# A change to a kernel

A Trainium2 kernel in Tile for eight cores. Each change is traced through the code before it is run; then its result is given, and at the end why.

## The inputs

From the reference program:

~~~python
kernel_name = 'mk_adj_ffn_d2_adj_r2_a0d0bd'
~~~

The reference program's inputs, by name, type and shape, before any split over the cores:

~~~text
x: bfloat16 [5000, 128]
adj: bfloat16 [5000, 5000]
L0_gnn_h0: bfloat16 [5000, 128]
L0_gnn_y: bfloat16 [5000, 16]
L0_ffn_Wr: bfloat16 [128, 8]
L0_ffn_W1s: bfloat16 [128, 512]
L0_ffn_b1s: bfloat16 [512]
L0_ffn_W2s: bfloat16 [512, 128]
L0_ffn_b2s: bfloat16 [128]
L0_ffn_W1p: bfloat16 [8, 128, 512]
L0_ffn_b1p: bfloat16 [8, 512]
L0_ffn_W2p: bfloat16 [8, 512, 128]
L0_ffn_b2p: bfloat16 [8, 128]
L1_gnn_weight: bfloat16 [257, 128]
L1_gnn_bias: bfloat16 [128]
L1_ffn_gate_w: bfloat16 [128, 8]
L1_ffn_gate_b: bfloat16 [8]
L1_ffn_W1: bfloat16 [8, 128, 256]
L1_ffn_b1: bfloat16 [8, 256]
L1_ffn_W2: bfloat16 [8, 256, 128]
L1_ffn_b2: bfloat16 [8, 128]
~~~

## The kernel

This version passes the check below. Lines that stand in the diff are not repeated here, as marked.

~~~python
import concourse.bass as bass
from concourse import mybir
from concourse.masks import make_identity
ACT = mybir.ActivationFunctionType
ALU = mybir.AluOpType
AX = mybir.AxisListType
BF = mybir.dt.bfloat16
F32 = mybir.dt.float32
U32 = mybir.dt.uint32
HF = mybir.dt.float16
P = 125
T = 5
R = 8
NT = P * T
D = 128
FS = 512
# ... lines 17 to 23 stand in the diff
        "x": (X, None),
        "L0_gnn_h0": (X, None),
        "L0_ffn_W1s": (None, X),
        "L0_ffn_b1s": (X,),
        "L0_ffn_W1p": (X, None, None),
        "L0_ffn_b1p": (X, None),
        "L1_ffn_W1": (X, None, None),
        "L1_ffn_b1": (X, None),
    }
def kernel(tc, ins, outs):
    nc = tc.nc
    out = outs[0]
    adj = ins["adj"]
    y = ins["L0_gnn_y"]
    C = y.shape[1]
    PS = bass.MemoryType.PSUM
    with tc.tile_pool(name="c", bufs=1) as cp, \
         tc.tile_pool(name="w", bufs=2) as wp, \
         tc.tile_pool(name="ps", bufs=2, space=PS) as pp:
        def sb(shape, dt, name, tag=None):
            return cp.tile(shape, dt, name=name, tag=tag or name)
# ... lines 45 to 72 stand in the diff
        nc.vector.tensor_copy(ident16[:], ident[:])
        ident32 = sb([128, 128], F32, "ident32")
        nc.vector.tensor_copy(ident32[:], ident[:])
        rowsel = sb([128, 8], F32, "rowsel")
        nc.vector.tensor_reduce(rowsel[:], ident.rearrange("p (s c) -> p s c", c=16), AX.X, ALU.add)
        zero = sb([128, 512], BF, "zero")
        nc.gpsimd.memset(zero[:], 0.0)
        ones1 = sb([1, P], BF, "ones1")
        nc.vector.memset(ones1[:], 1.0)
        onec = sb([P, 1], BF, "onec")
        nc.vector.memset(onec[:], 1.0)
        cen = sb([128, 128], BF, "cen")
        nc.vector.tensor_scalar(cen[:], ident[:], -1.0 / D, None, ALU.add)
        onesr = sb([1, 128], BF, "onesr")
# ... lines 87 to 92 stand in the diff
        def ln_stats(src, k, nm):
            st = wp.tile([P, T, 6], F32, name="st" + nm, tag="st")
            mv = wp.tile([P, T, 2], F32, name="mv" + nm, tag="mv")
            for t in range(k):
                nc.vector.bn_stats(st[:, t, :], src[:, t, :])
                nc.vector.bn_aggr(mv[:, t, :], st[:, t, :])
            rs = wp.tile([P, T, 1], F32, name="rs" + nm, tag="rs")
            ve = wp.tile([P, T], F32, name="ve" + nm, tag="ve")
            nc.vector.tensor_scalar(ve[:, :k], mv[:, :k, 1], 1e-5, None, ALU.add)
            nc.gpsimd.tensor_tensor(rs[:, :k, 0], ve[:, :k], phalf[:, :k], ALU.pow)
            return mv, rs
# ... lines 104 to 141 stand in the diff
        for q in range(T):
            nc.tensor.transpose(yps[:, q, :P], ypo[:, q].rearrange("p a c -> p (a c)"), ident[:P, :P])
        yTo = sb([128, NT], BF, "yTo")
        nc.vector.tensor_copy(yTo.rearrange("c (t p) -> c t p", t=T), yps[:, :, :P])
# ... lines 146 to 226 stand in the diff
            n = k * P
            xT = wp.tile([128, 3 * P], HF, name="xT" + nm, tag="xT", bufs=2)
# ... lines 229 to 234 stand in the diff
            for t in range(k):
                nc.tensor.matmul(lps[:, t, :], xT[:, t * P:(t + 1) * P], wr32[:, layer * E:(layer + 1) * E],
                                 start=True, stop=(layer == 0))
                if layer == 1:
                    nc.tensor.matmul(lps[:, t, :], ones1[:], br[:], start=False, stop=True)
            lg = wp.tile([P, T, E], F32, name="lg" + nm, tag="lg")
            nc.vector.tensor_copy(lg[:, :k, :], lps[:, :k, :])
            mx = wp.tile([P, T, 8], F32, name="mx" + nm, tag="mx")
            ix = wp.tile([P, T, 8], U32, name="ix" + nm, tag="ix")
            for t in range(k):
                nc.vector.max(mx[:, t, :], lg[:, t, :])
                nc.vector.max_index(ix[:, t, :], mx[:, t, :], lg[:, t, :])
            ixf = wp.tile([P, T, 2], F32, name="ixf" + nm, tag="ixf")
            nc.vector.tensor_copy(ixf[:, :k, :], ix[:, :k, 0:2])
            g = wp.tile([P, T, E], F32, name="g" + nm, tag="g")
            o2 = wp.tile([P, T, E], F32, name="o2" + nm, tag="o2")
            io = iota8[:].unsqueeze(1).to_broadcast([P, k, E])
            nc.vector.tensor_tensor(g[:, :k, :], io, ixf[:, :k, 0:1].to_broadcast([P, k, E]), ALU.is_equal)
            nc.vector.tensor_tensor(o2[:, :k, :], io, ixf[:, :k, 1:2].to_broadcast([P, k, E]), ALU.is_equal)
            if layer == 0:
                w = wp.tile([P, T, 3], F32, name="w" + nm, tag="w")
                nc.vector.tensor_tensor(w[:, :k, 2], mx[:, :k, 0], mx[:, :k, 1], ALU.subtract)
                nc.scalar.activation(w[:, :k, 2], w[:, :k, 2], ACT.Tanh, scale=0.5)
                nc.vector.tensor_scalar(w[:, :k, 0], w[:, :k, 2], 0.5, 0.5, ALU.mult, ALU.add)
                nc.vector.tensor_scalar(w[:, :k, 1], w[:, :k, 2], -0.5, 0.5, ALU.mult, ALU.add)
                nc.vector.tensor_tensor(g[:, :k, :], g[:, :k, :], w[:, :k, 0:1].to_broadcast([P, k, E]), ALU.mult)
                nc.vector.tensor_tensor(o2[:, :k, :], o2[:, :k, :], w[:, :k, 1:2].to_broadcast([P, k, E]), ALU.mult)
                nc.vector.tensor_tensor(g[:, :k, :], g[:, :k, :], o2[:, :k, :], ALU.add)
            else:
                nc.vector.tensor_tensor(g[:, :k, :], g[:, :k, :], o2[:, :k, :], ALU.add)
                nc.vector.tensor_tensor(lg[:, :k, :], lg[:, :k, :], mx[:, :k, 0:1].to_broadcast([P, k, E]), ALU.subtract)
                nc.scalar.activation(lg[:, :k, :], lg[:, :k, :], ACT.Tanh, scale=0.5)
                nc.vector.tensor_scalar(o2[:, :k, :], lg[:, :k, :], -1.0, 1.0, ALU.mult, ALU.add)
                nc.vector.reciprocal(o2[:, :k, :], o2[:, :k, :])
                nc.vector.scalar_tensor_tensor(lg[:, :k, :], lg[:, :k, :], 1.0, o2[:, :k, :], ALU.add, ALU.mult)
                w = wp.tile([P, T, 3], F32, name="w" + nm, tag="w")
                nc.vector.tensor_reduce(w[:, :k, 0], lg[:, :k, :], AX.X, ALU.add)
                nc.vector.reciprocal(w[:, :k, 1], w[:, :k, 0])
                nc.vector.tensor_tensor(g[:, :k, :], g[:, :k, :], lg[:, :k, :], ALU.mult)
                nc.vector.tensor_tensor(g[:, :k, :], g[:, :k, :], w[:, :k, 1:2].to_broadcast([P, k, E]), ALU.mult)
            nb = E + 1 if layer == 0 else E
            gbf = wp.tile([P, T, E + 1], BF, name="gbf" + nm, tag="gbf")
            if layer == 0:
                nc.gpsimd.memset(gbf[:, :, E:E + 1], 1.0)
            nc.vector.tensor_copy(gbf[:, :k, :E], g[:, :k, :])
            gps = psA([E + 1, T, P + 3], BF, "gps" + nm)
            for t in range(k):
                nc.tensor.transpose(gps[:nb, t, :P], gbf[:, t, :nb], ident[:P, :P])
# ... lines 283 to 403 stand in the diff
~~~

## The check

Each version is built for the chip and then run in the instruction-level simulator with its race detector on. The run must end, and the outputs must be finite and agree with the reference within bounds. A version can fail by a data race, a semaphore race, a deadlock, NaN or inf, wrong values, a read of memory that it has not written, or a refusal by the build. The simulator fills memory that was never written with NaN and refuses most reads of bytes that still belong to an earlier tile. Tile gives a tile its slot at its first write; tiles of one tag take their slots in the order in which the code first writes them, while other ready work may be reordered; a deadlock over slots is found when the kernel is built. The race detector takes semaphore waits and drains, with what follows from them, as order. Queue order serves between TensorE's matmuls and transposes, except in the row-tile case below; on another engine it does not order a compute instruction's write after an earlier compute instruction's read, whatever the distance. It also counts as data races, when nothing orders them, two engines on one PSUM bank and 32-partition quadrant, reads included; two matmuls from different row tiles of one tiling mode into one bank and quadrant; and two Pool instructions in which different Q7 cores both read or both write the same 16 partitions, the cores being counted from each operand's start partition. A wait on an engine's compute instruction covers its earlier compute instructions. Most reads of SBUF or PSUM bytes last written under another tensor's name are refused, padding included.

## Change 1, to the kernel above

~~~diff
--- before.py
+++ after.py
@@ -17,7 +17,7 @@
 H1 = 256
 E = 8
 WC = FS + FS // R + H1
-GROUPS = ((0, 2), (2, 5))
+GROUPS = ((0, 3), (3, 5))
 def input_shard_spec():
     X = ("core_a", "core_b", "hbm")
     return {
@@ -45,28 +45,45 @@
         def psA(shape, dt, name):
             return pp.tile(shape, dt, name=name, tag="A")
         def psM(shape, dt, name):
-            return pp.tile(shape, dt, name=name, tag="M")
+            return pp.tile(shape, dt, name=name, tag="M", bufs=3)
+        NOSYNC = mybir.DependencyInfo(mybir.DependencyClass.NoSync, mybir.DependencyReason.DATA)
+        SYNC = mybir.DependencyInfo(mybir.DependencyClass.Sync, mybir.DependencyReason.DATA)
+        def after(inst, first, info=NOSYNC):
+            tc.add_manual_dep(inst.ins, first.ins.name, info, reason="issue order")
+        xj = sb([P, T, D], BF, "xj")
+        nc.sync.dma_start(out=xj[:], in_=ins["x"].rearrange("(t p) d -> p t d", t=T))
+        yl = sb([P, R * T, C], BF, "yl")
+        yv = y.rearrange("(k p) c -> p k c", p=P)
+        nc.sync.dma_start(out=yl[:, :16], in_=yv[:, :16])
         pid = nc.sync.partition_id()
         row0 = nc.sync.snap(pid * NT)
-        xo = sb([P, T, D], BF, "xo")
-        nc.sync.dma_start(out=xo[:], in_=ins["x"].rearrange("(t p) d -> p t d", t=T))
-        wq = sb([128, WC], BF, "wq")
-        nc.scalar.dma_start(out=wq[:, :FS], in_=ins["L0_ffn_W1p"][0])
-        nc.scalar.dma_start(out=wq[:, FS:FS + 64], in_=ins["L0_ffn_W1s"][:, :])
-        nc.scalar.dma_start(out=wq[:, FS + 64:], in_=ins["L1_ffn_W1"][0])
-        bq = sb([1, WC], BF, "bq")
-        nc.scalar.dma_start(out=bq[:, :FS], in_=ins["L0_ffn_b1p"][:, :])
-        nc.scalar.dma_start(out=bq[:, FS:FS + 64], in_=ins["L0_ffn_b1s"].rearrange("(o f) -> o f", o=1))
-        nc.scalar.dma_start(out=bq[:, FS + 64:], in_=ins["L1_ffn_b1"][:, :])
-        wr = sb([128, 2 * E], BF, "wr")
-        nc.scalar.dma_start(out=wr[:, :E], in_=ins["L0_ffn_Wr"][:, :])
-        nc.scalar.dma_start(out=wr[:, E:], in_=ins["L1_ffn_gate_w"][:, :])
-        br = sb([1, E], BF, "br")
-        nc.scalar.dma_start(out=br[:], in_=ins["L1_ffn_gate_b"].rearrange("(o f) -> o f", o=1))
-        yl = sb([P, R, T, C], BF, "yl")
-        nc.sync.dma_start(out=yl[:], in_=y.rearrange("(r t p) c -> p r t c", r=R, t=T))
         ylo = sb([P, T, C], BF, "ylo")
-        nc.sync.dma_start(out=ylo[:], in_=y[bass.ds(row0, NT), :].rearrange("(t p) c -> p t c", t=T))
+        for ta, tb in GROUPS:
+            nc.sync.dma_start(out=ylo[:, ta:tb], in_=y[bass.ds(row0 + ta * P, (tb - ta) * P), :]
+                              .rearrange("(p t) c -> p t c", t=tb - ta))
+        def load_rows(gi, r):
+            ta, tb = GROUPS[gi]
+            rc = wp.tile([P, 3, NT], BF, name="rc", tag="rc", bufs=8)
+            d = nc.sync.dma_start(out=rc[:, :tb - ta], in_=adj[bass.ds(row0 + ta * P, (tb - ta) * P), r * NT:(r + 1) * NT]
+                                  .rearrange("(p t) j -> p t j", t=tb - ta))
+            return rc, d
+        lead = [max(0, 256 - (tb - ta) * P) for ta, tb in GROUPS]
+        def load_cols(gi, r):
+            ta, tb = GROUPS[gi]
+            n = (tb - ta) * P + lead[gi]
+            bc = wp.tile([P, 3, NT], BF, name="bc", tag="rc", bufs=8)
+            bc = bc.rearrange("p a b -> p (a b)")[:, :T * n].rearrange("p (t i) -> p t i", t=T)
+            lo = ta * P - lead[gi]
+            d = nc.sync.dma_start(out=bc, in_=adj[r * NT:(r + 1) * NT, bass.ds(row0 + lo, n)]
+                                  .rearrange("(t p) i -> p t i", t=T))
+            return bc, d
+        queue = [("r", g, r) for g in range(len(GROUPS)) for r in range(R)] + [("c", g, r) for g in range(len(GROUPS)) for r in range(R)]
+        big = {}
+        def pump(upto):
+            while queue and len(big) < upto:
+                q = queue.pop(0)
+                big[q] = load_rows(*q[1:]) if q[0] == "r" else load_cols(*q[1:])
+        pump(2)
         ident = sb([128, 128], BF, "ident")
         make_identity(nc, ident[:])
         ident16 = sb([128, 128], HF, "ident16")
@@ -87,6 +104,8 @@
         nc.vector.memset(onesr[:], 1.0 / D)
         phalf = sb([P, T], F32, "phalf")
         nc.gpsimd.memset(phalf[:], -0.5)
+        gel = sb([1, P], BF, "gel")
+        nc.scalar.activation(gel[:], ones1[:], ACT.Gelu)
         iota8 = sb([P, E], F32, "iota8")
         nc.gpsimd.iota(iota8[:], pattern=[[1, E]], base=0, channel_multiplier=0,
                        allow_small_or_imprecise_dtypes=True)
@@ -104,38 +123,19 @@
         XA = D + 1
         xa0 = sb([P, T, XA], HF, "xa0")
         nc.gpsimd.memset(xa0[:, :, D:XA], 1.0)
-        mv, rs = ln_stats(xo, T, "0")
+        mv, rs = ln_stats(xj, T, "0")
         for t in range(T):
-            nc.vector.tensor_scalar(xa0[:, t, :D], xo[:, t, :], mv[:, t, 0:1], rs[:, t, 0:1],
+            xa_last = nc.vector.tensor_scalar(xa0[:, t, :D], xj[:, t, :], mv[:, t, 0:1], rs[:, t, 0:1],
                                     ALU.subtract, ALU.mult)
-        wps = psM([128, 1024], F32, "wps")
-        for a, b in ((0, 512), (512, WC)):
-            nc.tensor.matmul(wps[:, a:b], cen[:], wq[:, a:b], start=True, stop=False)
-            nc.tensor.matmul(wps[:, a:b], onesr[:], bq[:, a:b], start=False, stop=True)
-        wown = sb([128, WC], HF, "wown")
-        for a, b, c in ((0, FS, 4), (FS, FS + 64, 4), (FS + 64, WC, 2)):
-            nc.scalar.activation(wown[:, a:b].rearrange("d (c f) -> d c f", c=c),
-                                 wps[:, a:b].rearrange("d (f c) -> d c f", c=c), ACT.Copy)
-        wr32 = sb([128, 2 * E], F32, "wr32")
-        nc.vector.tensor_copy(wr32[:], wr[:])
-        wall = sb([128, R, WC], HF, "wall")
+        warm = psM([128, 512], F32, "warm")
+        for i in range(14):
+            nc.tensor.matmul(warm[:, :512], zero[:, :128], zero[:], start=True, stop=True)
         xall = sb([P, R, T * XA], HF, "xall", tag="xall")
-        with tc.collective(replica_groups=[list(range(R))], shared_outs=[wall[:], xall[:]], sems=2) as cc:
-            sx, sw = cc.sems
+        with tc.collective(replica_groups=[list(range(R))], shared_outs=[xall[:]], sems=1) as cc:
+            (sx,) = cc.sems
             nx = cc.remote_dma_broadcast_einops(xall[:], xa0.rearrange("p t d -> p (t d)"), remote_sem=sx,
                                                 repeat="R p f -> S p R f")
-            nw = cc.remote_dma_broadcast_einops(wall[:], wown[:], remote_sem=sw, repeat="R p f -> S p R f")
             cc.wait_inc(sx, nx, acquire=[xall[:]])
-            cc.wait_inc(sw, nw, acquire=[wall[:]])
-        wsh = sb([128, 4, R, FS // R // 4], HF, "wsh")
-        nc.gpsimd.tensor_copy(wsh[:], wall[:, :, FS:FS + 64].rearrange("d r (c f) -> d c r f", c=4))
-        wshf = wsh.rearrange("d c r f -> d (c r f)")
-        yT = sb([128, T, P], BF, "yT")
-        yps = psA([128, T, P + 3], BF, "yps")
-        for q in range(T):
-            nc.tensor.transpose(yps[:, q, :P], yl.rearrange("p r t c -> p (r t c)")[:, q * 128:(q + 1) * 128],
-                                ident[:P, :P])
-        nc.vector.tensor_copy(yT[:], yps[:, :, :P])
         ypo = sb([P, T, 8, C], BF, "ypo")
         nc.vector.tensor_copy(ypo[:], ylo[:].unsqueeze(2).to_broadcast([P, T, 8, C]))
         yps = psA([128, T, P + 3], BF, "yps")
@@ -146,81 +146,139 @@
         yr = sb([128, 8, NT], BF, "yr")
         for s8 in range(8):
             nc.vector.tensor_scalar(yr[:, s8, :], yTo[:], rowsel[:, s8:s8 + 1], None, ALU.mult)
+        yT = sb([128, T, P], BF, "yT")
+        def make_yT(a, b):
+            yps = psA([128, T, P + 3], BF, "yps")
+            for q in range(a, b):
+                nc.tensor.transpose(yps[:, q, :P], yl.rearrange("p k c -> p (k c)")[:, q * 128:(q + 1) * 128],
+                                    ident[:P, :P])
+            nc.scalar.activation(yT[:, a:b], yps[:, a:b, :P], ACT.Copy)
+        make_yT(0, 2)
+        def load_w1():
+            nc.sync.dma_start(out=wq[:, :FS], in_=ins["L0_ffn_W1p"][0])
+            nc.sync.dma_start(out=wq[:, FS:FS + 64], in_=ins["L0_ffn_W1s"][:, :])
+            nc.sync.dma_start(out=wq[:, FS + 64:], in_=ins["L1_ffn_W1"][0])
+            nc.sync.dma_start(out=bq[:, :FS], in_=ins["L0_ffn_b1p"][:, :])
+            nc.sync.dma_start(out=bq[:, FS:FS + 64], in_=ins["L0_ffn_b1s"].rearrange("(o f) -> o f", o=1))
+            nc.sync.dma_start(out=bq[:, FS + 64:], in_=ins["L1_ffn_b1"][:, :])
+            nc.sync.dma_start(out=wr[:, :E], in_=ins["L0_ffn_Wr"][:, :])
+            nc.sync.dma_start(out=wr[:, E:], in_=ins["L1_ffn_gate_w"][:, :])
+            nc.sync.dma_start(out=br[:], in_=ins["L1_ffn_gate_b"].rearrange("(o f) -> o f", o=1))
+        wq = sb([128, WC], BF, "wq")
+        bq = sb([1, WC], BF, "bq")
+        wr = sb([128, 2 * E], BF, "wr")
+        br = sb([1, E], BF, "br")
+        wown = sb([128, WC], HF, "wown")
+        wr32 = sb([128, 2 * E], F32, "wr32")
+        wall = sb([128, R, WC], HF, "wall")
+        wsh = sb([128, 4, R, FS // R // 4], HF, "wsh")
+        wshf = wsh.rearrange("d c r f -> d (c r f)")
+        def prepare_w1():
+            for lo, hi, parts in ((0, FS, ((0, FS, 4),)), (FS, WC, ((FS, FS + 64, 4), (FS + 64, WC, 2)))):
+                wps = psM([128, 512], F32, "wps")
+                nc.tensor.matmul(wps[:, :hi - lo], cen[:], wq[:, lo:hi], start=True, stop=False)
+                nc.tensor.matmul(wps[:, :hi - lo], onesr[:], bq[:, lo:hi], start=False, stop=True)
+                for a, b, c in parts:
+                    nc.scalar.activation(wown[:, a:b].rearrange("d (c f) -> d c f", c=c),
+                                         wps[:, a - lo:b - lo].rearrange("d (f c) -> d c f", c=c), ACT.Copy)
+            nc.vector.tensor_copy(wr32[:], wr[:])
+            with tc.collective(replica_groups=[list(range(R))], shared_outs=[wall[:]], sems=1) as cc:
+                (sw,) = cc.sems
+                nw = cc.remote_dma_broadcast_einops(wall[:], wown[:], remote_sem=sw, repeat="R p f -> S p R f")
+                cc.wait_inc(sw, nw, acquire=[wall[:]])
+            nc.gpsimd.tensor_copy(wsh[:], wall[:, :, FS:FS + 64].rearrange("d r (c f) -> d c r f", c=4))
+        w2p = sb([128, E, 4, D], BF, "w2p")
+        w2s = sb([128, 4, D], BF, "w2s")
+        b2 = sb([E + 1, D], BF, "b2")
+        v2 = sb([128, E, 2, D], BF, "v2")
+        b2b = sb([E, D], BF, "b2b")
+        gw = sb([128, 2, D], BF, "gw")
+        gwe = sb([P, D], BF, "gwe")
+        gb = sb([P, D], BF, "gb")
+        xo = sb([P, T, D], BF, "xo")
+        h0 = sb([P, T, D], BF, "h0")
+        x1 = sb([P, T, D], F32, "x1")
+        def load_w2():
+            for ta, tb in GROUPS:
+                for dst, src in ((xo, "x"), (h0, "L0_gnn_h0")):
+                    nc.sync.dma_start(out=dst[:, ta:tb], in_=ins[src][ta * P:tb * P, :]
+                                      .rearrange("(p t) d -> p t d", t=tb - ta))
+            nc.vector.scalar_tensor_tensor(x1[:], h0[:], 0.1, xo[:], ALU.mult, ALU.add)
+            nc.sync.dma_start(out=w2p[:], in_=ins["L0_ffn_W2p"].rearrange("e (f c) d -> f e c d", c=4))
+            nc.sync.dma_start(out=w2s[:], in_=ins["L0_ffn_W2s"].rearrange("(f c) d -> f c d", c=4))
+            nc.sync.dma_start(out=b2[:E, :], in_=ins["L0_ffn_b2p"][:, :])
+            nc.sync.dma_start(out=b2[E:E + 1, :], in_=ins["L0_ffn_b2s"].rearrange("(o f) -> o f", o=1))
+        def load_w3():
+            nc.sync.dma_start(out=gw[:], in_=ins["L1_gnn_weight"][0:256, :].rearrange("(a d) o -> d a o", a=2))
+            nc.sync.dma_start(out=gwe[:], in_=ins["L1_gnn_weight"][256:257, :].partition_broadcast(P))
+            nc.sync.dma_start(out=gb[:], in_=ins["L1_gnn_bias"].rearrange("(o f) -> o f", o=1).partition_broadcast(P))
+            nc.sync.dma_start(out=b2b[:], in_=ins["L1_ffn_b2"][:, :])
+            nc.sync.dma_start(out=v2[:], in_=ins["L1_ffn_W2"].rearrange("e (f c) d -> f e c d", c=2))
+        fillers = []
+        def fill(ns):
+            while ns > 0 and fillers:
+                try:
+                    ns -= next(fillers[0])
+                except StopIteration:
+                    fillers.pop(0)
+        def run(gen):
+            for gap in gen:
+                fill(gap)
+        def bank(gi, name):
+            tl = pp.tile([P, 512], F32, name=name, tag="S%d" % gi, bufs=1)
+            nc.tensor.matmul(tl[:], zero[:, :P], zero[:], start=True, stop=False, skip_group_check=True)
+            return tl
         at = sb([P, R * T, NT], BF, "at")
-        h0 = sb([P, T, D], BF, "h0")
-        nc.gpsimd.dma_start(out=h0[:], in_=ins["L0_gnn_h0"].rearrange("(t p) d -> p t d", t=T))
-        x1 = sb([P, T, D], F32, "x1")
-        nc.vector.scalar_tensor_tensor(x1[:], h0[:], 0.1, xo[:], ALU.mult, ALU.add)
-        S = pp.tile([P, 2, 512], F32, name="S", tag="S", bufs=1)
-        for b in range(2):
-            nc.tensor.matmul(S[:, b, :], zero[:, :P], zero[:], start=True, stop=False, skip_group_check=True)
-        nev = S[:, 1, 2 * XA:2 * XA + T]
-        Sv = [S[:, t // 3, (t % 3) * XA:(t % 3 + 1) * XA] for t in range(T)]
-        for r in range(R):
-            rc = wp.tile([P, T, NT], BF, name="rc", tag="rc", bufs=3)
-            nc.sync.dma_start(out=rc[:], in_=adj[bass.ds(row0, NT), r * NT:(r + 1) * NT]
-                              .rearrange("(t p) j -> p t j", t=T))
-            bc = wp.tile([P, T, NT], BF, name="bc", tag="bc", bufs=3)
-            nc.sync.dma_start(out=bc[:], in_=adj[r * NT:(r + 1) * NT, bass.ds(row0, NT)]
-                              .rearrange("(t p) i -> p t i", t=T))
-            for u in range(T):
-                k = r * T + u
-                aps = psA([P, T, P + 3], BF, "aps")
-                for t in range(T):
-                    nc.tensor.transpose(aps[:, t, :P], rc[:, t, u * P:(u + 1) * P], ident[:P, :P])
-                mps = psM([P, 1024], F32, "mps")
-                for a, b in ((0, 512), (512, NT)):
-                    nc.tensor.matmul(mps[:, a:b], yT[:, k // 8, :], yr[:, k % 8, a:b], start=True, stop=True)
-                nc.scalar.activation(at[:, k, :].rearrange("j (t p) -> j t p", t=T), aps[:, :, :P], ACT.Copy)
-                am = wp.tile([P, NT], BF, name="am", tag="am", bufs=4)
-                nc.vector.tensor_tensor(am[:], mps[:, :NT], at[:, k, :], ALU.mult)
-                for t in range(T):
-                    nc.tensor.matmul(Sv[t], am[:, t * P:(t + 1) * P], xall[:, r, u * XA:(u + 1) * XA],
-                                     start=False, stop=(k == R * T - 1), skip_group_check=True)
-                pr = wp.tile([P, NT], BF, name="pr", tag="pr", bufs=4)
-                eng = nc.vector if k % 3 == 2 else nc.gpsimd
-                eng.tensor_tensor(pr[:], at[:, k, :], bc[:, u, :], ALU.mult)
-                for t in range(T):
-                    nc.tensor.matmul(nev[:, t:t + 1], pr[:, t * P:(t + 1) * P], onec[:], start=False,
-                                     stop=(k == R * T - 1), skip_group_check=True)
-        w2p = sb([128, E, 4, D], BF, "w2p")
-        nc.gpsimd.dma_start(out=w2p[:], in_=ins["L0_ffn_W2p"].rearrange("e (f c) d -> f e c d", c=4))
-        w2s = sb([128, 4, D], BF, "w2s")
-        nc.gpsimd.dma_start(out=w2s[:], in_=ins["L0_ffn_W2s"].rearrange("(f c) d -> f c d", c=4))
-        b2 = sb([E + 1, D], BF, "b2")
-        nc.gpsimd.dma_start(out=b2[:E, :], in_=ins["L0_ffn_b2p"][:, :])
-        nc.gpsimd.dma_start(out=b2[E:E + 1, :], in_=ins["L0_ffn_b2s"].rearrange("(o f) -> o f", o=1))
-        v2 = sb([128, E, 2, D], BF, "v2")
-        nc.gpsimd.dma_start(out=v2[:], in_=ins["L1_ffn_W2"].rearrange("e (f c) d -> f e c d", c=2))
-        b2b = sb([E, D], BF, "b2b")
-        nc.gpsimd.dma_start(out=b2b[:], in_=ins["L1_ffn_b2"][:, :])
-        gw = sb([128, 2, D], BF, "gw")
-        nc.gpsimd.dma_start(out=gw[:], in_=ins["L1_gnn_weight"][0:256, :].rearrange("(a d) o -> d a o", a=2))
-        gwe = sb([P, D], BF, "gwe")
-        nc.gpsimd.dma_start(out=gwe[:], in_=ins["L1_gnn_weight"][256:257, :].partition_broadcast(P))
-        gb = sb([P, D], BF, "gb")
-        nc.gpsimd.dma_start(out=gb[:], in_=ins["L1_gnn_bias"].rearrange("(o f) -> o f", o=1).partition_broadcast(P))
-        rl = sb([P, T, 2], F32, "rl")
-        for b, (a, e) in enumerate(((0, 3), (3, 5))):
-            sv = S[:, b, :(e - a) * XA].rearrange("p (t d) -> p t d", d=XA)
-            nc.vector.tensor_scalar(rl[:, a:e, 0:1], sv[:, :, D:XA], 1e-12, None, ALU.max)
-        nc.vector.reciprocal(rl[:, :, 1], rl[:, :, 0])
-        nc.vector.tensor_scalar(rl[:, :, 1], rl[:, :, 1], 0.9, None, ALU.mult)
-        for t in range(T):
-            nc.vector.scalar_tensor_tensor(x1[:, t, :], Sv[t][:, :D], rl[:, t, 1:2], x1[:, t, :],
-                                           ALU.mult, ALU.add)
-        ne = sb([P, T], F32, "ne")
-        nc.vector.tensor_copy(ne[:], nev)
-        O = pp.tile([P, 2, 512], F32, name="O", tag="S", bufs=1)
-        for b in range(2):
-            nc.tensor.matmul(O[:, b, :], zero[:, :P], zero[:], start=True, stop=False, skip_group_check=True)
-        Ov = [O[:, t // 3, (t % 3) * D:(t % 3 + 1) * D] for t in range(T)]
+        Sb = {}
+        def phase1(gi, hooks):
+            ta, tb = GROUPS[gi]
+            k = tb - ta
+            n = k * P
+            kk = 512 // n
+            S = Sb[gi] = bank(gi, "S%d" % gi)
+            pend = []
+            def drain(keep):
+                while len(pend) > keep:
+                    js, am = pend.pop(0)
+                    for a, j in enumerate(js):
+                        for t in range(k):
+                            nc.tensor.matmul(S[:, t * XA:(t + 1) * XA], am[:, a * n + t * P:a * n + (t + 1) * P],
+                                             xall[:, j // T, (j % T) * XA:(j % T + 1) * XA],
+                                             start=False, stop=(j == R * T - 1), skip_group_check=True)
+            for i, j0 in enumerate(range(0, R * T, kk)):
+                js = list(range(j0, min(j0 + kk, R * T)))
+                if j0 in hooks:
+                    hooks[j0]()
+                pump(gi * R + j0 // T + 5)
+                aps = psA([P, kk * k, P + 3], BF, "aps")
+                for a, j in enumerate(js):
+                    rc = big[("r", gi, j // T)][0]
+                    u = j % T
+                    for t in range(k):
+                        nc.tensor.transpose(aps[:, a * k + t, :P], rc[:, t, u * P:(u + 1) * P], ident[:P, :P])
+                mps = psM([P, 512], F32, "mps")
+                for a, j in enumerate(js):
+                    nc.tensor.matmul(mps[:, a * n:(a + 1) * n], yT[:, j // 8, :], yr[:, j % 8, ta * P:tb * P],
+                                     start=True, stop=True, skip_group_check=True)
+                m = len(js)
+                dst = at[:, j0:j0 + m, ta * P:tb * P]
+                nc.scalar.activation(dst.rearrange("j a (t p) -> j a t p", p=P),
+                                     aps[:, :m * k, :P].rearrange("j (a t) p -> j a t p", t=k), ACT.Copy)
+                am = wp.tile([P, 512], BF, name="am", tag="am", bufs=10)
+                nc.vector.tensor_tensor(am[:, :m * n].rearrange("j (a i) -> j a i", i=n),
+                                        mps[:, :m * n].rearrange("j (a i) -> j a i", i=n), dst, ALU.mult)
+                pend.append((js, am))
+                drain(2 if gi or i >= 12 else 7)
+                yield m * k * 200
+            drain(0)
+            yield 100
         def normed_T(src, k, nm):
             mv, rs = ln_stats(src, k, nm)
-            xs = wp.tile([P, T, D], F32, name="xs" + nm, tag="xs")
+            xs = wp.tile([P, 3, D], F32, name="xs" + nm, tag="xs")
             for t in range(k):
                 nc.vector.tensor_scalar(xs[:, t, :], src[:, t, :], mv[:, t, 0:1], rs[:, t, 0:1],
                                         ALU.subtract, ALU.mult)
+            yield 5000
             tp = psA([128, 512], F32, "tp" + nm)
             for t in range(k):
                 nc.tensor.transpose(tp[:, t * P:(t + 1) * P], xs[:, t, :], ident32[:P, :P])
@@ -229,6 +287,7 @@
             nc.vector.tensor_scalar(xT[:, :n], tp[:, :n], 1.0, None, ALU.add)
             xT32 = wp.tile([128, 3 * P], F32, name="xT32" + nm, tag="xT32", bufs=2)
             nc.scalar.activation(xT32[:, :n], tp[:, :n], ACT.Copy)
+            yield 700
             return xT, xT32
         def route(xT, k, layer, nm):
             lps = psA([P, T, E], F32, "lps" + nm)
@@ -283,121 +342,186 @@
             gT = wp.tile([E + 1, T * P], BF, name="gT" + nm, tag="gT")
             nc.vector.tensor_copy(gT[:nb, :k * P].rearrange("p (t i) -> p t i", i=P), gps[:nb, :k, :P])
             return g, gT
-        def gelu_block(lhs, xT, n, hsz, nm):
-            h = wp.tile([128, 4 * hsz], HF, name="h" + nm, tag="h", bufs=4)
-            per = 512 // n if n <= 512 else 0
-            i = 0
-            while i < len(lhs):
-                m = min(len(lhs) - i, 2 * per)
-                hp = psM([128, 2, 512], F32, "hp" + nm)
-                for c in range(m):
-                    nc.tensor.matmul(hp[:, c // per, (c % per) * n:(c % per + 1) * n], lhs[i + c], xT[:, :n],
-                                     start=True, stop=True, skip_group_check=True)
-                src = hp[:, :m // per, :per * n]
-                dst = h[:, i * n:(i + m) * n].rearrange("p (b x) -> p b x", b=m // per)
-                nc.scalar.activation(dst, src, ACT.Gelu)
-                i += m
-            return h[:, :len(lhs) * n].rearrange("p (c n) -> p c n", n=n)
-        zall = sb([P, R, T * D], HF, "zall", tag="yr")
+        def feed(xT, xT32, k, layer, nm, src, acc, last=None):
+            n = k * P
+            per = 512 // n
+            if layer == 0:
+                units = [(wall[:, 0, :FS], [(0, w2p[:, 0])]), (wshf, [(-1, w2s)])]
+                units += [(wall[:, e, :FS], [(e, w2p[:, e])]) for e in range(1, E)]
+                units = [([w[:, c * 128:(c + 1) * 128] for c in range(4)], s2) for w, s2 in units]
+            else:
+                units = [([wall[:, e + c // 2, FS + 64 + (c % 2) * 128:FS + 64 + (c % 2) * 128 + 128] for c in range(4)],
+                          [(e, v2[:, e]), (e + 1, v2[:, e + 1])]) for e in range(0, E, 2)]
+            def first(lhs):
+                h = wp.tile([128, 4 * 375], HF, name="h" + nm, tag="h", bufs=3)
+                for i in range(0, 4, per):
+                    hp = psM([128, 512], F32, "hp" + nm)
+                    for c in range(per):
+                        nc.tensor.matmul(hp[:, c * n:(c + 1) * n], lhs[i + c], xT[:, :n],
+                                         start=True, stop=True, skip_group_check=True)
+                    nc.scalar.activation(h[:, i * n:(i + per) * n], hp[:, :per * n], ACT.Gelu)
+                return h
+            hs = [first(units[0][0])]
+            g, gT = route(xT32, k, layer, nm)
+            base = src
+            for i, (lhs, s2) in enumerate(units):
+                if i + 1 < len(units):
+                    hs.append(first(units[i + 1][0]))
+                yield 600 if layer == 0 else 300
+                h = hs.pop(0)
+                nch = 4 // len(s2)
+                for b, (e, w2) in enumerate(s2):
+                    yps = psA([P, 4, D], F32, "yps" + nm)
+                    for t in range(k):
+                        for c in range(nch):
+                            o = (b * nch + c) * n + t * P
+                            nc.tensor.matmul(yps[:, t, :], h[:, o:o + P], w2[:, c, :],
+                                             start=(c == 0), stop=(c == nch - 1 and e >= 0))
+                        if e < 0:
+                            nc.tensor.matmul(yps[:, t, :], gT[:, t * P:(t + 1) * P], b2[:], start=False, stop=True)
+                    if e < 0:
+                        nc.vector.tensor_tensor(acc, yps[:, :k, :], base, ALU.add)
+                    else:
+                        fin = last is not None and e == E - 1
+                        for t in range(k):
+                            nc.vector.scalar_tensor_tensor(last[:, t, :] if fin else acc[:, t, :], yps[:, t, :],
+                                                           g[:, t, e:e + 1], base[:, t, :], ALU.mult, ALU.add)
+                    base = acc
+                if layer == 1 and i == 0:
+                    bps = psA([P, 4, D], F32, "bps" + nm)
+                    for t in range(k):
+                        nc.tensor.matmul(bps[:, t, :], gT[:E, t * P:(t + 1) * P], b2b[:], start=True, stop=True)
+                    nc.vector.tensor_tensor(acc, bps[:, :k, :], acc, ALU.add)
+        zall = sb([P, R, T * D], HF, "zall")
         g2 = [zall[:, :, a * D:b * D] for a, b in GROUPS]
         x2 = sb([P, T, D], F32, "x2")
         x2n = sb([P, T, D], HF, "x2n")
-        cc2 = tc.collective(replica_groups=[list(range(R))], shared_outs=[zall[:]], sems=len(GROUPS))
-        with cc2 as cc:
-            for gi, (ta, tb) in enumerate(GROUPS):
-                k = tb - ta
-                n = k * P
-                nm = "a%d" % gi
-                xT, xT32 = normed_T(x1[:, ta:tb], k, nm)
-                g, gT = route(xT32, k, 0, nm)
-                acc = x2[:, ta:tb]
-                for e in range(-1, E):
-                    if e < 0:
-                        lhs = [wshf[:, c * 128:(c + 1) * 128] for c in range(4)]
-                        w2 = w2s
-                    else:
-                        lhs = [wall[:, e, c * 128:(c + 1) * 128] for c in range(4)]
-                        w2 = w2p[:, e]
-                    h = gelu_block(lhs, xT, n, 375, nm)
-                    yps = psA([P, T, D], F32, "yps" + nm) if k > 4 else psA([P, 4, D], F32, "yps" + nm)
-                    for t in range(k):
-                        if e < 0:
-                            nc.tensor.matmul(yps[:, t, :], gT[:, t * P:(t + 1) * P], b2[:], start=True, stop=False)
-                        for c in range(4):
-                            nc.tensor.matmul(yps[:, t, :], h[:, c, t * P:(t + 1) * P], w2[:, c, :],
-                                             start=(e >= 0 and c == 0), stop=(c == 3))
-                    if e < 0:
-                        nc.vector.tensor_tensor(acc, yps[:, :k, :], x1[:, ta:tb], ALU.add)
-                    else:
-                        for t in range(k):
-                            nc.vector.scalar_tensor_tensor(acc[:, t, :], yps[:, t, :], g[:, t, e:e + 1],
-                                                           acc[:, t, :], ALU.mult, ALU.add)
-                mv, rs = ln_stats(acc, k, "b%d" % gi)
+        rl = sb([P, T, 2], F32, "rl")
+        xqs = {}
+        def stage2(gi, cc):
+            ta, tb = GROUPS[gi]
+            k = tb - ta
+            n = k * P
+            nm = "a%d" % gi
+            sv = Sb[gi][:, :k * XA].rearrange("p (t d) -> p t d", d=XA)
+            nc.vector.tensor_scalar(rl[:, ta:tb, 0:1], sv[:, :, D:XA], 1e-12, None, ALU.max)
+            nc.vector.reciprocal(rl[:, ta:tb, 1], rl[:, ta:tb, 0])
+            nc.vector.tensor_scalar(rl[:, ta:tb, 1], rl[:, ta:tb, 1], 0.9, None, ALU.mult)
+            for t in range(k):
+                nc.vector.scalar_tensor_tensor(x1[:, ta + t, :], sv[:, t, :D], rl[:, ta + t, 1:2], x1[:, ta + t, :],
+                                               ALU.mult, ALU.add)
+            xT, xT32 = yield from normed_T(x1[:, ta:tb], k, nm)
+            acc = x2[:, ta:tb]
+            yield from feed(xT, xT32, k, 0, nm, x1[:, ta:tb], acc)
+            mv, rs = ln_stats(acc, k, "b%d" % gi)
+            for t in range(k):
+                nc.vector.tensor_scalar(x2n[:, ta + t, :], acc[:, t, :], mv[:, t, 0:1], rs[:, t, 0:1],
+                                        ALU.subtract, ALU.mult)
+            yield 4000
+            tp = psA([128, 4, 128], HF, "tq%d" % gi)
+            for t in range(k):
+                nc.tensor.transpose(tp[:, t, :P], x2n[:, ta + t, :], ident16[:P, :P])
+            xj2 = sb([128, n], HF, "xj%d" % gi)
+            nc.vector.tensor_copy(xj2.rearrange("d (p t) -> d t p", t=k), tp[:, :k, :P])
+            xq = sb([128, k, P], HF, "xq%d" % gi)
+            nc.scalar.activation(xq[:], tp[:, :k, :P], ACT.Copy)
+            yield 700
+            zp = psA([P, 4, D], F32, "zp%d" % gi)
+            for t in range(k):
+                nc.tensor.matmul(zp[:, t, :], xj2[:, t * P:(t + 1) * P], gw[:, 1, :], start=True, stop=True)
+            z = sb([P, k, D], HF, "z%d" % gi)
+            nc.scalar.activation(z[:], zp[:, :k, :], ACT.Copy)
+            ni = cc.remote_dma_broadcast_einops(g2[gi], z.rearrange("p t d -> p (t d)"),
+                                                remote_sem=cc.sems[gi], repeat="R p f -> S p R f")
+            cc.wait_inc(cc.sems[gi], ni, acquire=[g2[gi]])
+            xqs[gi] = xq
+        ne = sb([P, T], F32, "ne")
+        def diagonal(gi):
+            ta, tb = GROUPS[gi]
+            k = tb - ta
+            DG = pp.tile([P, 512], F32, name="DG%d" % gi, tag="DG", bufs=1)
+            for j in range(R * T):
+                pump((2 + gi) * R + j // T + 6)
+                bc = big[("c", gi, j // T)][0]
+                bv = bc[:, j % T, lead[gi]:].rearrange("j (p t) -> j t p", t=k)
                 for t in range(k):
-                    nc.vector.tensor_scalar(x2n[:, ta + t, :], acc[:, t, :], mv[:, t, 0:1], rs[:, t, 0:1],
-                                            ALU.subtract, ALU.mult)
-                tp = psA([128, 4, 128], HF, "tq%d" % gi)
-                for t in range(k):
-                    nc.tensor.transpose(tp[:, t, :P], x2n[:, ta + t, :], ident16[:P, :P])
-                xq = sb([128, k, P], HF, "xq%d" % gi)
-                nc.vector.tensor_copy(xq[:], tp[:, :k, :P])
-                zp = psA([P, 4, D], F32, "zp%d" % gi)
-                for t in range(k):
-                    nc.tensor.matmul(zp[:, t, :], xq[:, t, :], gw[:, 1, :], start=True, stop=True)
-                z = sb([P, k, D], HF, "z%d" % gi)
-                nc.scalar.activation(z[:], zp[:, :k, :], ACT.Copy)
-                ni = cc.remote_dma_broadcast_einops(g2[gi], z.rearrange("p t d -> p (t d)"),
-                                                    remote_sem=cc.sems[gi], repeat="R p f -> S p R f")
-                cc.wait_inc(cc.sems[gi], ni, acquire=[g2[gi]])
-                for t in range(k):
-                    nc.tensor.matmul(Ov[ta + t], xq[:, t, :], gw[:, 0, :], start=False, stop=False,
-                                     skip_group_check=True)
-        nc.vector.tensor_tensor(x2[:], x2[:], gb[:].unsqueeze(1).to_broadcast([P, T, D]), ALU.add)
-        for t in range(T):
-            nc.vector.scalar_tensor_tensor(x2[:, t, :], gwe[:], ne[:, t:t + 1], x2[:, t, :], ALU.mult, ALU.add)
-        for gi, (ta, tb) in enumerate(GROUPS):
-            fin = gi == len(GROUPS) - 1
-            for to in range(T):
-                for r in range(R):
-                    for t in range(ta, tb):
-                        nc.tensor.matmul(Ov[to], at[:, r * T + t, to * P:(to + 1) * P], g2[gi][:, r, (t - ta) * D:(t - ta + 1) * D],
-                                         start=False, stop=(fin and r == R - 1 and t == tb - 1), skip_group_check=True)
+                    nc.tensor.matmul(DG[:, t * P:(t + 1) * P], at[:, j, (ta + t) * P:(ta + t + 1) * P], bv[:, t, :],
+                                     start=(j == 0 and t == 0), stop=(j == R * T - 1), skip_group_check=True)
+                yield k * 66
+            dgm = wp.tile([P, 3, P], F32, name="dgm", bufs=1)
+            nc.vector.tensor_tensor(dgm[:, :k, :], DG[:, :k * P].rearrange("p (t i) -> p t i", i=P),
+                                    ident[:P, :P].unsqueeze(1).to_broadcast([P, k, P]), ALU.mult)
+            nc.vector.tensor_reduce(ne[:, ta:tb], dgm[:, :k, :], AX.X, ALU.add)
+        Ob = {}
+        def open_O(gi):
+            ta, tb = GROUPS[gi]
+            O = Ob[gi] = bank(gi, "O%d" % gi)
+            for t in range(tb - ta):
+                nc.tensor.matmul(O[:, t * D:(t + 1) * D], xqs[gi][:, t, :], gw[:, 0, :], start=False, stop=False,
+                                 skip_group_check=True)
+        def neighbours(gz, gi):
+            za, zb = GROUPS[gz]
+            ta, tb = GROUPS[gi]
+            O = Ob[gi]
+            for r in range(R):
+                for v in range(za, zb):
+                    for t in range(tb - ta):
+                        nc.tensor.matmul(O[:, t * D:(t + 1) * D], at[:, r * T + v, (ta + t) * P:(ta + t + 1) * P],
+                                         g2[gz][:, r, (v - za) * D:(v - za + 1) * D],
+                                         start=False, stop=(gz == len(GROUPS) - 1 and r == R - 1 and v == zb - 1),
+                                         skip_group_check=True)
+                    yield (tb - ta) * 66
+        def residual2(gi):
+            ta, tb = GROUPS[gi]
+            k = tb - ta
+            nc.vector.tensor_tensor(x2[:, ta:tb], x2[:, ta:tb], gb[:].unsqueeze(1).to_broadcast([P, k, D]), ALU.add)
+            for t in range(ta, tb):
+                nc.vector.scalar_tensor_tensor(x2[:, t, :], gwe[:], ne[:, t:t + 1], x2[:, t, :], ALU.mult, ALU.add)
         oall = sb([P, R, T * D], BF, "oall", tag="xall")
         og = [oall[:, :, a * D:b * D] for a, b in GROUPS]
         x3 = sb([P, T, D], F32, "x3")
         x4 = sb([P, T, D], BF, "x4")
-        cc3 = tc.collective(replica_groups=[list(range(R))], shared_outs=[oall[:]], sems=len(GROUPS))
-        with cc3 as cc:
-            for gi, (ta, tb) in enumerate(GROUPS):
-                k = tb - ta
-                n = k * P
-                nm = "d%d" % gi
-                acc = x3[:, ta:tb]
-                for t in range(k):
-                    nc.vector.tensor_tensor(acc[:, t, :], Ov[ta + t], x2[:, ta + t, :], ALU.add)
-                xT, xT32 = normed_T(acc, k, nm)
-                g, gT = route(xT32, k, 1, nm)
-                bps = psA([P, 4, D], F32, "bps" + nm)
-                for t in range(k):
-                    nc.tensor.matmul(bps[:, t, :], gT[:E, t * P:(t + 1) * P], b2b[:], start=True, stop=True)
-                nc.vector.tensor_tensor(acc, bps[:, :k, :], acc, ALU.add)
-                for e in range(0, E, 2):
-                    lhs = [wall[:, e + c // 2, FS + 64 + (c % 2) * 128:FS + 64 + (c % 2) * 128 + 128] for c in range(4)]
-                    h = gelu_block(lhs, xT, n, 375, nm)
-                    for ee in range(2):
-                        yps = psA([P, 4, D], F32, "yps" + nm)
-                        for t in range(k):
-                            for c in range(2):
-                                nc.tensor.matmul(yps[:, t, :], h[:, 2 * ee + c, t * P:(t + 1) * P], v2[:, e + ee, c, :],
-                                                 start=(c == 0), stop=(c == 1))
-                        fin = e + ee == E - 1
-                        for t in range(k):
-                            nc.vector.scalar_tensor_tensor(x4[:, ta + t, :] if fin else acc[:, t, :], yps[:, t, :],
-                                                           g[:, t, e + ee:e + ee + 1], acc[:, t, :], ALU.mult, ALU.add)
-                ni = cc.remote_dma_broadcast_einops(og[gi], x4[:, ta:tb].rearrange("p t d -> p (t d)"),
-                                                    remote_sem=cc.sems[gi], repeat="R p f -> S p R f")
-                cc.wait_inc(cc.sems[gi], ni, acquire=[og[gi]])
-        ov = out.rearrange("(r t p) d -> p r t d", r=R, t=T)
-        for gi, (ta, tb) in enumerate(GROUPS):
-            for t in range(ta, tb):
-                (nc.sync if t % 2 else nc.scalar).dma_start(out=ov[:, :, t, :], in_=oall[:, :, t * D:(t + 1) * D])
+        def stage4(gi, cc):
+            ta, tb = GROUPS[gi]
+            k = tb - ta
+            nm = "d%d" % gi
+            acc = x3[:, ta:tb]
+            for t in range(k):
+                nc.vector.tensor_tensor(acc[:, t, :], Ob[gi][:, t * D:(t + 1) * D], x2[:, ta + t, :], ALU.add)
+            xT, xT32 = yield from normed_T(acc, k, nm)
+            yield from feed(xT, xT32, k, 1, nm, acc, acc, x4[:, ta:tb])
+            ni = cc.remote_dma_broadcast_einops(og[gi], x4[:, ta:tb].rearrange("p t d -> p (t d)"),
+                                                remote_sem=cc.sems[gi], repeat="R p f -> S p R f")
+            cc.wait_inc(cc.sems[gi], ni, acquire=[og[gi]])
+            nc.sync.dma_start(out=out.rearrange("(r n) d -> r n d", r=R)[:, ta * P:tb * P, :]
+                              .rearrange("r (p t) d -> p r (t d)", t=k), in_=og[gi])
+        run(phase1(0, {4: load_w1, 8: lambda: make_yT(2, 5), 14: prepare_w1, 15: load_w2}))
+        load_w3()
+        with tc.collective(replica_groups=[list(range(R))], shared_outs=[zall[:]], sems=len(GROUPS)) as cc:
+            fillers.append(phase1(1, {}))
+            run(stage2(0, cc))
+            fill(1e9)
+            pump(22)
+            fillers.append(diagonal(0))
+            def mid():
+                open_O(0)
+                yield 100
+                yield from neighbours(0, 0)
+                yield from diagonal(1)
+            fillers.append(mid())
+            run(stage2(1, cc))
+        open_O(1)
+        run(neighbours(0, 1))
+        fill(1e9)
+        residual2(0)
+        residual2(1)
+        run(neighbours(1, 0))
+        fillers.append(neighbours(1, 1))
+        with tc.collective(replica_groups=[list(range(R))], shared_outs=[oall[:]], sems=len(GROUPS)) as cc:
+            s40, s41 = stage4(0, cc), stage4(1, cc)
+            def second():
+                for _ in s41:
+                    yield 500
+            fillers.append(second())
+            run(s40)
+            fill(1e9)
~~~

### Trace

1. Hunks in order.
 - `GROUPS` becomes (0,3),(3,5).
 - Loads: tag M gets `bufs=3`. `xo` at the head becomes `xj`. `yl` becomes [P, 40, 16], `ylo` is loaded per group, and the loaders `load_rows`, `load_cols` and `pump` share tag `rc` with 8 slots.
 - `gel` is a Gelu on `ones1`.
 - `xa0` comes from `xj`. `warm` matmuls are added. The first collective now shares only `xall`.
 - The `yT` build is split into `make_yT(a, b)`. Weight loads become functions, the collective on `wall` moves into `prepare_w1`, and `S` becomes one bank per group (tags S0, S1) used by the generator `phase1`.
 - `normed_T` yields, and `xs` shrinks to 3 tiles.
 - `feed`, `stage2`, `diagonal` (tag DG), `neighbours`, `stage4` and the driver replace the straight loops.

2. PSUM. Tag A has 2 slots, M has 3, and S0, S1 and DG have 1 each, which makes 8. The largest A tile is `tp` at 512 fp32 = 2048 bytes; `yps` is 5·128·2 = 1280, and `aps` is 768 or 1024. M tiles are 512 fp32. Every tile takes one bank, so all 8 are used and none is exceeded. `S0` gives way to `O0` under one tag: `open_O(0)` is driven after `stage2(0)` has read `Sb[0]`, so the release exists.

3. SBUF, in bytes per partition. The large constants are `at` 50000, `wall` 13312, `xall` 10320, `zall` 10240, `yr` 10000, `w2p` 8192 and `v2` 4096. With the smaller ones the pool "c" comes to about 142424. Pool "w" holds `rc` 8·3750 = 30000, `am` 10240, `h` 9000, `xs` 3072, `xT32` 3000, `gT` 2500 and the rest, about 63192. The total is near 205600 against about 208 KiB. About 7 KiB remain, more than the padding of the small tiles takes.

4. Does the ring of 8 `rc` slots lock up? In `phase1(0)` at j0=0, `pump(5)` loads r=0..4; at j0=35 it reaches 12, and tiles 8..11 wait for r=0..3 of group 0, which are read first. In `phase1(1)` the last pump is 8+7+5 = 20, so column tile 16 needs the slot of row tile 8, already consumed. `pump(22)` stands after `fill(1e9)`. In `diagonal(0)` the bound runs from 22 to 29; tile 28 takes the slot of tile 20 (c=4), which is read before r=7. The sync queue holds the weight loads too, but each stands behind row loads whose releases do not depend on those weights. No cycle appears.

5. Column shapes. `lead` is [0, 6]. Group 0 has T·n = 5·375 = 1875 elements, exactly 3·625. Group 1 has n=256, lo=369 and 1280 elements. `bv` skips 6 and keeps 250. In bounds.

6. Node order. Rows in `rc`, `ylo`, `xo`, `h0` and the output all use "(p t)" inside a group, while the j side (`xj`, `yl`, `bc`) uses "(t p)". `xj2` is written through "d (p t) -> d t p", so `z` returns to j order before the broadcast. `at[:, r*T+v, ...]` with `g2[gz]` therefore pairs the same nodes. The permutations agree.

7. Who writes all of `yl` before it is transposed? The tile is `sb([P, R * T, C], BF, "yl")`, k = 0..39. The passing code filled it with one DMA over all r and t. The new code has `nc.sync.dma_start(out=yl[:, :16], in_=yv[:, :16])`, which covers k = 0..15, or flattened columns 0..255 at C=16.

8. The reads: `make_yT(0, 2)` transposes q=0 and q=1, columns 0..255, all written. `phase1(0)` has k=3, n=375, kk=1, so j0 takes every value 0..39 and hook 8 fires `make_yT(2, 5)`. There q=2 reads columns 256..383 (k=16..23), q=3 reads 384..511 and q=4 reads 512..639. A second DMA for `yl[:, 16:]` is needed.

9. Is that DMA elsewhere? The remaining lines use `yv` nowhere. `load_w1` (hook 4) writes only `wq`, `bq`, `wr` and `br`. `load_w2` and `load_w3` write `xo`, `h0`, `w2p`, `w2s`, `b2`, `gw`, `gwe`, `gb`, `b2b` and `v2`. `load_rows` and `load_cols` read `adj`. `ylo` is a different tile. The elided stretches are the diff's own lines or the printed kernel, so no part of the program is unseen. `yl[:, 16:40]`, 768 bytes per partition, has no writer.

10. Consequence by hand. The transposes at j0=8 read never-written SBUF under `yl`, filled with NaN. If taken, the values go to `yT[:, 2:5]`; at j=16 `yT[:, j // 8, :]` is `yT[:, 2]`, so `mps` and `am` would be NaN, and `drain` would add that to `S0`. Slot assignment does not stop the build: the tile was first written by the k<16 DMA.

11. Remaining places, briefly. `rowsel` has columns 0..7 and `yr` is built as before. `bank` opens its bank with `start=True` over 512 columns, and later matmuls accumulate with `start=False` on set bits. DG's first matmul starts at (j=0, t=0); the other t find clear bits and overwrite, by the Trainium skill's PSUM page on bits cleared per bank and quadrant. `feed` with e<0 keeps the group open until `gT` closes it. `x1` is formed in `load_w2` at j0=15, before `stage2`. `wall` is acquired in `prepare_w1` at 14, before `feed`. GpSimd's operands in `wsh` are SBUF only.

12. Weighing. Nothing found stops the build: space fits, the banks are exactly 8, and the slot order closes. The missing load of k=16..39 is met on every schedule, at the q=2 transpose, ahead of any output. It is a read of bytes nobody wrote; NaN in the outputs would be its later sign. The forecast is a failure by reading unwritten memory.

Verdict before the run: it reads memory that it has not written, or goes out of bounds (chance of passing: 3 in 100).

### Result

The version produced NaN or inf.

~~~text
concourse.bass_interp.WorkerFailure: Worker process crashed during simulation: 1 (exit code 1), 2 (exit code 1), 3 (exit code 1), 4 (exit code 1), 5 (exit code 1), 6 (exit code 1), 7 (exit code 1), 8 (exit code 1)
Worker 1 raised bass_rust.NonfiniteError: yps_333 has 48000 nan elements, 100%
(The other workers' errors are in this exception's `raised`, and on stderr.)
~~~

## Trying a fix

Steps 7 to 10 found this fault. The message's `yps_333` fits the tile of `make_yT(2, 5)`: its three transposes q=2..4 write 128·3·125 = 48000 elements, all NaN because `yl[:, 16:]` has no writer. Hook 4 runs before hook 8, so `load_w1` can supply the rest while keeping the split load.

~~~diff
--- before.py
+++ after.py
@@ -156,4 +156,5 @@
         make_yT(0, 2)
         def load_w1():
+            nc.sync.dma_start(out=yl[:, 16:], in_=yv[:, 16:])
             nc.sync.dma_start(out=wq[:, :FS], in_=ins["L0_ffn_W1p"][0])
             nc.sync.dma_start(out=wq[:, FS:FS + 64], in_=ins["L0_ffn_W1s"][:, :])
~~~

The added DMA writes k=16..39, exactly what q=2..4 read, and it is traced at j0=4, before the transposes at j0=8, which then wait for it. It takes no new tile or space, waits on no slot, and has 125·24 = 3000 short runs. The order of nodes and the ring of `rc` slots hold on recounting. What remains is a fault in the later interleaved stages or collectives, which the early stop could have hidden. Chance of passing: 80 in 100.

The patched version passed the check.

The run confirms that the missing load was the only fault the check could see; the patched version was not run on a chip. The line cures the fault: `yl[:, 16:]` now has a writer. The split load and the late `make_yT(2, 5)` stay. The same line could also stand straight after the first `yl` load, which was not tried.

## Why change 1 failed

A semaphore wait orders a read only behind writes that the program contains. Tile therefore had no write of the bytes that the transposes of q = 2, 3, 4 read to make them wait for, and by the check's rule the simulator fills never-written memory with NaN. Before the change, one DMA over all r and t wrote the whole of `yl` ahead of every transpose.

On a chip (not run) the code itself shows harm: `yT[:, 2:5]` would be made from leftover SBUF bytes and multiplies every block j = 16 to 39 of the sums, whether or not those bytes are NaN.

The trace in hindsight. The forecast of a failure was right, and so was the cause it named; but the check reported NaN or inf, not a read of unwritten memory, which the verdict and the last sentence of step 12 gave as the kind of failure. Steps 7 to 9 decided it, and they hold.

Step 12 is false in "NaN in the outputs would be its later sign": NaN was the first sign, in a PSUM tile, before any output.

The result settles step 10's "If taken": the transposes ran. It also settles that space and slots built, as steps 2 to 4 concluded. Step 4 is false in saying that `pump(5)` loads r=0..4: `pump(2)` had already loaded r=0 and 1, so `pump(5)` loads r=2..4, which leaves the step's count of slots unchanged. The pass of the patched version bears out the conclusions of steps 5, 6 and 11 as far as the check reaches.

To carry over. When a change splits one load of a tile into parts, compare the range of every reader with the index ranges that the loads before it in the code write together.
